# A change to a kernel

A Trainium2 kernel in Tile for eight cores. Each change is traced through the code before it is run; then its result is given, and at the end why.

## The inputs

From the reference program:

~~~python
kernel_name = 'mk_adaln_d1_jaxref_r4_b2df3d'
~~~

The reference program's inputs, by name, type and shape, before any split over the cores:

~~~text
L0_attn_x: bfloat16 [2, 2048, 256]
L0_attn_Wq: bfloat16 [256, 256]
L0_attn_bq: bfloat16 [256]
L0_attn_Aq: bfloat16 [8, 256]
L0_attn_Bq: bfloat16 [256, 8]
L0_attn_Wk: bfloat16 [256, 256]
L0_attn_bk: bfloat16 [256]
L0_attn_Ak: bfloat16 [8, 256]
L0_attn_Bk: bfloat16 [256, 8]
L0_attn_Wv: bfloat16 [256, 256]
L0_attn_bv: bfloat16 [256]
L0_attn_Av: bfloat16 [8, 256]
L0_attn_Bv: bfloat16 [256, 8]
L0_attn_Wo: bfloat16 [256, 256]
L0_attn_bo: bfloat16 [256]
L0_attn_Ao: bfloat16 [8, 256]
L0_attn_Bo: bfloat16 [256, 8]
L0_ffn_gate_w: bfloat16 [8, 256]
L0_ffn_shared_gate: bfloat16 [512, 256]
L0_ffn_shared_up: bfloat16 [512, 256]
L0_ffn_shared_down: bfloat16 [256, 512]
L0_ffn_r_gate: bfloat16 [8, 512, 256]
L0_ffn_r_up: bfloat16 [8, 512, 256]
L0_ffn_r_down: bfloat16 [8, 256, 512]
L0_c: bfloat16 [2, 256]
L0_wmod: bfloat16 [256, 1536]
~~~

## The kernel

This version passes the check below.

~~~python
import numpy as np
import concourse.bass as bass
import concourse.tile as tile
from concourse import mybir
dt = mybir.dt
AF = mybir.ActivationFunctionType
OP = mybir.AluOpType
F32, F16, BF, I32 = dt.float32, dt.float16, dt.bfloat16, dt.int32
KAPPA = 3.6
EPS = 1e-5
SQRT_MAGIC = 532487669.0
NQ = 128
FLOOR = 768
NBS = (3, 2)
def input_shard_spec():
    return {"L0_attn_x": ("core_a", None, None), "L0_c": ("core_a", None)}
def _constants():
    c = np.zeros((128, 4 * 128 + 2), np.float32)
    c[:, 0:128] = np.eye(128)
    for r in range(4):
        a = 32 * r
        c[a : a + 16, 128 + a + 16] = 1.0
        c[a : a + 16, 256 + a : 256 + a + 16] = KAPPA * KAPPA
        c[a + 16, 384 + a : 384 + a + 32] = 1.0
        c[a + 16, 512] = 1.0
        c[a + 16, 513] = -1.0
    return c.astype(mybir.dt.np(BF))
def kernel(tc: tile.TileContext, ins: dict, outs: list) -> None:
    nc = tc.nc
    P = "L0_attn_"
    x_d = ins[P + "x"]
    out_d = outs[0]
    PS = bass.MemoryType.PSUM
    ET = mybir.EngineType
    with (
        nc.allow_low_precision(reason="16-bit operands of matmuls"),
        tc.manual_schedule(),
        tc.tile_pool(name="sb", bufs=1) as sb,
        tc.tile_pool(name="pp", bufs=5) as pp,
        tc.tile_pool(name="psS", bufs=1, space=PS) as psS,
        tc.tile_pool(name="psA", bufs=1, space=PS) as psA,
        tc.tile_pool(name="psM", bufs=2, space=PS) as psM,
    ):
        wk_cm = tc.tile_pool(name="wk", bufs=2)
        wk = wk_cm.__enter__()
        pro_cm = tc.tile_pool(name="pro", bufs=1)
        pro = pro_cm.__enter__()
        cols = [0]
        cost = [0.0]
        def mm(o, lhsT, rhs, **kw):
            n = 1
            for d in rhs.shape[1:]:
                n *= d
            cols[0] += n
            cost[0] += max(67.0, n / 2.4)
            nc.tensor.matmul(o, lhsT, rhs, skip_group_check=True, **kw)
        heat = sb.tile([128, 512], BF, name="heat")
        nc.vector.memset(heat[:], 0.0)
        def warm(n):
            if n > 0:
                t = psM.tile([128, 512], F32, name="warm", tag="m")
                for _ in range(n):
                    mm(t[:], heat[:, 0:128], heat[:], start=True, stop=True)
        pid = nc.sync.partition_id()
        X = [pro.tile([128, 4, 256], BF, name=f"X{j}") for j in range(4)]
        WT = {n: pro.tile([128, 2, 256], BF, name="WT" + n) for n in "kqv"}
        Wo = pro.tile([128, 2, 256], BF, name="Wo")
        pair_of = {"k": ("kq", 0), "q": ("kq", 1), "v": ("vo", 0), "o": ("vo", 1)}
        A2, B2 = {}, {}
        for p2 in ("kq", "vo"):
            A2[p2] = pro.tile([64, 256], BF, name="A2" + p2)
            B2[p2] = pro.tile([128, 2, 2, 32], BF, name="B2" + p2)
            nc.vector.memset(B2[p2][:], 0.0)
        def load_x(j):
            src = x_d[0, bass.ds(((pid + j) % 4) * 512, 512), :]
            nc.sync.dma_start(X[j][:], src.rearrange("(t p) d -> p t d", p=128))
        def load_a(eng, n):
            p2, i = pair_of[n]
            eng.dma_start(A2[p2][32 * i : 32 * i + 8, :], ins[P + "A" + n][:, :])
        def load_b(eng, n):
            p2, i = pair_of[n]
            eng.dma_start(B2[p2][:, :, i, 0:8], ins[P + "B" + n][:, :].rearrange("(t p) c -> p t c", p=128))
        wmod = pro.tile([128, 2, 1536], BF, name="wmod")
        wm_src = ins["L0_wmod"][:, :].rearrange("(t p) c -> p t c", p=128)
        rows = {}
        for n in ("bq", "bv"):
            rows[n] = pro.tile([1, 16, 32], BF, name="row" + n)
            nc.vector.memset(rows[n][:], 0.0)
        def load_row(n):
            nc.gpsimd.dma_start(rows[n][:, :, 0:16], ins[P + n][:].rearrange("(o h d) -> o h d", o=1, d=16))
        tab = sb.tile([128, 514], BF, name="tab")
        nc.gpsimd.dma_start(tab[:], nc.inline_tensor(_constants(), name="cst_tab")[:])
        idb, s1, kmask = tab[:, 0:128], tab[:, 128:256], tab[:, 256:384]
        cc_ = pro.tile([128, 2], BF, name="cc_")
        nc.scalar.dma_start(cc_[:], ins["L0_c"][0, :].rearrange("(t p) -> p t", p=128))
        load_x(0)
        load_b(nc.scalar, "k")
        load_b(nc.scalar, "q")
        nc.scalar.preload_act_table_set("exp_and_others")
        nc.gpsimd.dma_start(wmod[:, :, 0:512], wm_src[:, :, 0:512])
        nc.sync.dma_start_transpose(WT["k"][:], ins[P + "Wk"][:, :])
        nc.sync.dma_start_transpose(WT["q"][:], ins[P + "Wq"][:, :])
        load_a(nc.gpsimd, "k")
        load_a(nc.gpsimd, "q")
        load_row("bq")
        load_b(nc.gpsimd, "v")
        load_b(nc.gpsimd, "o")
        load_a(nc.gpsimd, "v")
        load_a(nc.gpsimd, "o")
        nc.sync.dma_start_transpose(WT["v"][:], ins[P + "Wv"][:, :])
        load_x(1)
        load_x(2)
        load_x(3)
        nc.sync.dma_start(wmod[:, :, 512:1536], wm_src[:, :, 512:1536])
        nc.sync.dma_start(Wo[:], ins[P + "Wo"][:, :].rearrange("(t p) c -> p t c", p=128))
        bq_row = rows["bq"][:].rearrange("o h d -> o (h d)")
        bv_row = rows["bv"][:].rearrange("o h d -> o (h d)")
        bo_bc = pro.tile([128, 256], BF, name="bo_bc")
        gwn = pro.tile([8, 256], BF, name="gwn")
        def load_rest():
            load_row("bv")
            nc.gpsimd.dma_start(bo_bc[:], ins[P + "bo"][:].partition_broadcast(128))
            nc.gpsimd.dma_start(gwn[:], ins["L0_ffn_gate_w"][:, :])
        wgT = sb.tile([128, 2, 4608], BF, name="wgT")
        wuT = sb.tile([128, 2, 4608], BF, name="wuT")
        wdT = sb.tile([128, 4, 2304], BF, name="wdT")
        for dst, rn, sn in ((wgT, "r_gate", "shared_gate"), (wuT, "r_up", "shared_up")):
            nc.sync.dma_start_transpose(dst[:, :, 4096:4608], ins["L0_ffn_" + sn][:, :])
            nc.sync.dma_start_transpose(dst[:, :, 0:4096], ins["L0_ffn_" + rn][:, :, :].rearrange("e f h -> (e f) h"))
        nc.sync.dma_start_transpose(wdT[:, :, 2048:2304], ins["L0_ffn_shared_down"][:, :])
        nc.sync.dma_start_transpose(wdT[:, :, 0:2048], ins["L0_ffn_r_down"][:, :, :].rearrange("e h f -> (e h) f"))
        wkT = pro.tile([128, 2, 16, 32], F16, name="wkT")
        wqT = pro.tile([128, 2, 16, 32], F16, name="wqT")
        wks = pro.tile([128, 2, 16, 32], F16, name="wks", tag="wks")
        for t in (wkT, wqT, wks):
            nc.vector.memset(t[:], 0.0)
        ones = sb.tile([128, 128], BF, name="ones")
        nc.vector.memset(ones[:], 1.0)
        V = [sb.tile([128, 4, 302], BF, name=f"V{j}") for j in range(4)]
        def vh(j):
            return V[j][:, :, 0:288].rearrange("p t (h d) -> p t h d", d=18)
        def v_pad(j, eng):
            eng.memset(vh(j)[:, :, :, 16:18], 1.0)
            eng.memset(V[j][:, :, 288:302], 0.0)
        mhalf = sb.tile([128, 4], F32, name="mhalf")
        nc.gpsimd.memset(mhalf[:], -0.5)
        id16 = sb.tile([128, 128], F16, name="id16")
        nc.vector.tensor_copy(id16[:], idb)
        sgn = sb.tile([128, 2], F32, name="sgn")
        nc.vector.tensor_copy(sgn[:], tab[:, 512:514])
        kone, qneg = sgn[:, 0:1], sgn[:, 1:2]
        selF = sb.tile([128, 128], F32, name="selF")
        th = pro.tile([128, 2], F32, name="th")
        sc2 = pro.tile([128, 2], F16, name="sc2")
        sa = sb.tile([128, 2], F32, name="sa")
        ca1 = sb.tile([128, 2], F32, name="ca1")
        ca2 = sb.tile([128, 2], F32, name="ca2")
        def mod_cols(mp, ms):
            for k, m in enumerate(ms):
                for h in range(2):
                    for t in range(2):
                        nc.tensor.matmul(
                            mp[:, 2 * k + h : 2 * k + h + 1],
                            wmod[:, t, 256 * m + 128 * h : 256 * m + 128 * h + 128],
                            sc2[:, t : t + 1],
                            start=(t == 0),
                            stop=(t == 1),
                            skip_group_check=True,
                        )
        bt = {p2: pro.tile([64, 256], BF, name="bt" + p2) for p2 in ("kq", "vo")}
        def lora_bt(p2, bp):
            for t in range(2):
                mm(bp[:, 128 * t : 128 * t + 128], B2[p2][:, t].rearrange("p n r -> p (n r)"), idb, start=True, stop=True)
            nc.vector.tensor_copy(bt[p2][:], bp)
        def lora(n, o, a_t=None):
            p2, i = pair_of[n]
            rows_ = slice(32 * i, 32 * i + 8)
            for cc in range(2):
                mm(o[:, cc, :], A2[p2][rows_, 128 * cc : 128 * cc + 128], bt[p2][rows_, :], start=True, stop=True, tile_position=(32 * i, 0))
        def w_out(dst, n, o):
            nc.vector.scalar_tensor_tensor(out=dst, in0=o, scalar=2.0, in1=WT[n][:].rearrange("p c (h d) -> p c h d", d=16), op0=OP.mult, op1=OP.add)
        gm = pro.tile([128, 4, 128], F16, name="gm")
        st = pro.tile([128, 16, 6], F32, name="st")
        mv = pro.tile([128, 16, 2], F32, name="mv")
        rs = pro.tile([128, 16], F32, name="rs")
        nm = pro.tile([128, 16], F32, name="nm")
        zt = {}
        def zb(t):
            if t // 4 not in zt:
                zt[t // 4] = pro.tile([128, 4, 256], F16, name="z", bufs=2)
            return zt[t // 4][:, t % 4, :]
        hT = {0: pro.tile([128, 2, 512], F16, name="hT0")}
        def stats(t):
            nc.vector.bn_stats(st[:, t, :], X[t // 4][:, t % 4, :])
            nc.vector.bn_aggr(mv[:, t, :], st[:, t, :])
        def rstd(t0, t1):
            nc.gpsimd.tensor_scalar(out=rs[:, t0:t1], in0=mv[:, t0:t1, 1], scalar1=EPS, scalar2=None, op0=OP.add)
            nc.gpsimd.tensor_tensor(out=rs[:, t0:t1], in0=rs[:, t0:t1], in1=mhalf[:, 0 : t1 - t0], op=OP.pow)
            nc.gpsimd.tensor_scalar(out=nm[:, t0:t1], in0=mv[:, t0:t1, 0], scalar1=-1.0, scalar2=None, op0=OP.mult)
            nc.gpsimd.tensor_mul(nm[:, t0:t1], nm[:, t0:t1], rs[:, t0:t1])
        def norm(t, eng):
            xt = X[t // 4][:, t % 4, :]
            if eng == "act":
                nc.scalar.activation(zb(t), xt, AF.Identity, scale=rs[:, t : t + 1], bias=nm[:, t : t + 1])
            else:
                nc.gpsimd.tensor_scalar(
                    out=zb(t), in0=xt, scalar1=rs[:, t : t + 1], scalar2=nm[:, t : t + 1], op0=OP.mult, op1=OP.add
                )
        def flip(t, tp):
            for cc in range(2):
                nc.tensor.transpose(tp[:, cc, 128 * (t % 4) : 128 * (t % 4) + 128], zb(t)[:, 128 * cc : 128 * cc + 128], id16[:])
        def modulate(j, tp, a, b, act):
            for cc in range(2):
                if act:
                    nc.scalar.activation(hT[j][:, cc, a:b], tp[:, cc, a:b], AF.Identity, scale=ca1[:, cc : cc + 1], bias=sa[:, cc : cc + 1])
                else:
                    nc.vector.tensor_scalar(
                        out=hT[j][:, cc, a:b], in0=tp[:, cc, a:b], scalar1=ca1[:, cc : cc + 1], scalar2=sa[:, cc : cc + 1], op0=OP.mult, op1=OP.add
                    )
        kT = [[sb.tile([128, 512], F16, name=f"kT{g}_{j}") for j in range(4)] for g in range(4)]
        qT = [sb.tile([128, 4, NQ], F16, name=f"qT{c}") for c in range(4)]
        done = set()
        def hw(w, cc, g):
            return w[:, cc, 4 * g : 4 * g + 4, :].rearrange("p h d -> p (h d)")
        def proj_q(c, g0, ng):
            gs = range(g0, g0 + ng)
            qp = psM.tile([128, ng, NQ], F32, name="qp", tag="m")
            for g in gs:
                for cc in range(2):
                    mm(qp[:, g - g0, :], hw(wqT, cc, g), hT[0][:, cc, NQ * c : NQ * c + NQ], start=(cc == 0), stop=False)
                mm(qp[:, g - g0, :], bq_row[:, 128 * g : 128 * g + 128], ones[0:1, 0:NQ], start=False, stop=True)
            qq = pro.tile([128, 4 - g0, NQ], F16, name="qq", tag=f"qq{g0}")[:, 0:ng, :]
            nc.vector.tensor_scalar(out=qq, in0=qp[:], scalar1=0.25, scalar2=None, op0=OP.mult)
            yield 1
            gq = psM.tile([128, ng, NQ], F32, name="gq", tag="m")
            for g in gs:
                mm(gq[:, g - g0, :], gm[:, g, :], qq[:, g - g0, :], start=True, stop=True)
            tq = pro.tile([128, 4 - g0, NQ], BF, name="tq", tag=f"tq{g0}")[:, 0:ng, :]
            nc.vector.tensor_mul(tq, gq[:], qq)
            yield 1
            uq = psM.tile([128, ng, NQ], F32, name="uq", tag="m")
            mm(uq[:], s1, tq, start=True, stop=True)
            mr = pro.tile([128, 4 - g0, NQ], F32, name="mr", tag=f"mr{g0}")[:, 0:ng, :]
            nc.vector.tensor_scalar(
                out=mr.bitcast(I32), in0=uq[:].bitcast(I32), scalar1=0.5, scalar2=SQRT_MAGIC, op0=OP.mult, op1=OP.add
            )
            nc.vector.scalar_tensor_tensor(out=qT[c][:, g0 : g0 + ng, :], in0=mr, scalar=qneg, in1=qq, op0=OP.mult, op1=OP.add)
            done.update(("q", c, g) for g in gs)
            yield 1
        def k_mm(o, g, j):
            for cc in range(2):
                mm(o, hw(wkT, cc, g), hT[j][:, cc, :], start=(cc == 0), stop=(cc == 1))
        def k_out(o, g, j, act):
            if act:
                nc.scalar.activation(kT[g][j][:], o, AF.Identity, bias=kone)
            else:
                nc.vector.tensor_scalar(out=kT[g][j][:], in0=o, scalar1=kone, scalar2=None, op0=OP.add)
            done.add(("k", g, j))
        def proj_k(g, j):
            kp = psM.tile([128, 512], F32, name="kp", tag="m")
            k_mm(kp[:], g, j)
            k_out(kp[:], g, j, False)
            yield 1
        wvT = pro.tile([128, 2, 256], F16, name="wvT")
        def wv_prep():
            wpv = psM.tile([128, 2, 256], F32, name="wpv", tag="m")
            lora_bt("vo", wpv[0:64, 0, :])
            yield 1
            wpv = psM.tile([128, 2, 256], F32, name="wpv", tag="m")
            lora("v", wpv)
            nc.vector.scalar_tensor_tensor(out=wvT[:], in0=wpv[:], scalar=2.0, in1=WT["v"][:], op0=OP.mult, op1=OP.add)
            yield 1
        def proj_v(j):
            for t in (0, 2):
                vp = psM.tile([128, 512], F32, name="vp", tag="m")
                for i in range(2):
                    for cc in range(2):
                        mm(vp[:, 256 * i : 256 * i + 256], hT[j][:, cc, 128 * (t + i) : 128 * (t + i) + 128], wvT[:, cc, :], start=(cc == 0), stop=(cc == 1))
                nc.vector.tensor_copy(vh(j)[:, t : t + 2, :, 0:16], vp[:].rearrange("p (t h d) -> p t h d", t=2, d=16))
                yield 1
            done.add(("v", j))
        def ln(j, eng="pool"):
            t0 = 4 * j
            for t in range(t0, t0 + 4):
                stats(t)
            rstd(t0, t0 + 4)
            for t in range(t0, t0 + 4):
                norm(t, eng)
            yield 0
        def block(j):
            hT[j] = pro.tile([128, 2, 512], F16, name="hT", bufs=2)
            tp = psM.tile([128, 2, 512], F16, name="tp", tag="m", padded_shape=[128, 2, 512])
            for t in range(4 * j, 4 * j + 4):
                flip(t, tp)
            modulate(j, tp, 0, 512, False)
            yield 1
            for g in range(4):
                yield from proj_k(g, j)
            yield from proj_v(j)
        ga_bc = sb.tile([128, 256], F32, name="ga_bc")
        gb_bc = sb.tile([128, 256], F32, name="gb_bc")
        woT = sb.tile([128, 4, 256], F16, name="woT")
        xr = sb.tile([128, 4, 256], F32, name="xr")
        gwT = sb.tile([128, 2, 8], BF, name="gwT")
        sbm = sb.tile([128, 2], F32, name="sbm")
        cb1 = sb.tile([128, 2], F32, name="cb1")
        iota = sb.tile([128, 8], F32, name="iota")
        def gate_bc(dst, m, half):
            g_ = psM.tile([128, 256], F32, name="g_", tag="m")
            for t in range(2):
                mm(g_[:], sc2[:, t : t + 1].to_broadcast([128, 128]), wmod[:, t, 256 * m : 256 * m + 256], start=(t == 0), stop=(t == 1))
            gv = pro.tile([128, 256], F32, name="gv", tag="t256", bufs=3)
            nc.vector.tensor_scalar(out=gv[:], in0=g_[:], scalar1=0.5, scalar2=None, op0=OP.mult)
            sg = pro.tile([128, 256], F32, name="sg", tag="t256", bufs=3)
            one = 0.5 if half else 1.0
            nc.gpsimd.tensor_scalar(out=sg[:], in0=gv[:], scalar1=0.0, scalar2=2.0 * one, op0=OP.is_ge, op1=OP.mult)
            ng = pro.tile([128, 256], F32, name="ng", tag="t256", bufs=3)
            nc.gpsimd.tensor_scalar(out=ng[:], in0=gv[:], scalar1=-1.0, scalar2=0.25, op0=OP.mult, op1=OP.max)
            nc.vector.tensor_tensor(out=ng[:], in0=gv[:], in1=ng[:], op=OP.max)
            nc.vector.scalar_tensor_tensor(out=dst[:], in0=sg[:], scalar=-one, in1=ng[:], op0=OP.add, op1=OP.mult)
        def late():
            for e in range(8):
                nc.gpsimd.memset(iota[:, e : e + 1], float(e))
            Wop = pro.tile([128, 2, 16, 32], BF, name="Wop", tag="wks")
            nc.gpsimd.memset(Wop[:], 0.0)
            nc.gpsimd.tensor_copy(Wop[:, :, :, 0:16], Wo[:].rearrange("p t (h d) -> p t h d", d=16))
            Aop = pro.tile([64, 16, 32], BF, name="Aop")
            nc.gpsimd.memset(Aop[:], 0.0)
            nc.gpsimd.tensor_copy(Aop[32:40, :, 0:16], A2["vo"][32:40, :].rearrange("p (h d) -> p h d", d=16))
            bto = pro.tile([64, 256], BF, name="bto")
            nc.gpsimd.tensor_scalar(out=bto[32:40, :], in0=bt["vo"][32:40, :], scalar1=2.0, scalar2=None, op0=OP.mult)
            mp2 = psM.tile([128, 512], F32, name="mp2", tag="m")
            mod_cols(mp2[:, 0:4], (3, 4))
            nc.vector.tensor_scalar(out=sbm[:], in0=mp2[:, 0:2], scalar1=0.5, scalar2=None, op0=OP.mult)
            nc.vector.tensor_scalar(out=cb1[:], in0=mp2[:, 2:4], scalar1=0.5, scalar2=1.0, op0=OP.mult, op1=OP.add)
            yield 1
            gate_bc(ga_bc, 2, False)
            yield 1
            gate_bc(gb_bc, 5, True)
            yield 1
            for g0 in (0, 2):
                op_ = psM.tile([128, 2, 256], F32, name="op_", tag="m")
                for g in (g0, g0 + 1):
                    for ot in range(2):
                        o = op_[:, g - g0, 128 * ot : 128 * ot + 128]
                        mm(o, Wop[:, ot, 4 * g : 4 * g + 4, :].rearrange("p h d -> p (h d)"), idb, start=True, stop=False)
                        mm(
                            o, Aop[32:40, 4 * g : 4 * g + 4, :].rearrange("p h d -> p (h d)"), bto[32:40, 128 * ot : 128 * ot + 128],
                            start=False, stop=True, tile_position=(32, 0),
                        )
                nc.vector.tensor_mul(woT[:, g0 : g0 + 2, :], op_[:], ga_bc[:].rearrange("p (o c) -> p o c", o=1).to_broadcast([128, 2, 256]))
                yield 1
            bvp = psM.tile([128, 4], F32, name="bvp", tag="m")
            for g in range(4):
                mm(bvp[:, g : g + 1], bv_row[:, 128 * g : 128 * g + 128], ones[0:1, 0:1], start=True, stop=True)
            bvc = pro.tile([128, 4], F16, name="bvc")
            nc.vector.tensor_copy(bvc[:], bvp[:])
            yield 1
            bop = psM.tile([128, 256], F32, name="bop", tag="m")
            for g in range(4):
                mm(bop[:], bvc[:, g : g + 1].to_broadcast([128, 128]), woT[:, g, :], start=(g == 0), stop=(g == 3))
            gbo = pro.tile([128, 256], F32, name="gbo", tag="t256", bufs=3)
            gb1 = pro.tile([128, 256], F32, name="gb1", tag="t256", bufs=3)
            nc.gpsimd.tensor_mul(gb1[:], ga_bc[:], bo_bc[:])
            nc.vector.tensor_add(gbo[:], gb1[:], bop[:])
            for t in range(4):
                nc.gpsimd.tensor_add(xr[:, t, :], X[0][:, t, :], gbo[:])
            yield 1
            gwp = psM.tile([128, 2, 8], BF, name="gwp", tag="m")
            for cc in range(2):
                nc.tensor.transpose(gwp[:, cc, :], gwn[:, 128 * cc : 128 * cc + 128], idb[0:8, 0:8])
            nc.vector.tensor_copy(gwT[:], gwp[:])
            yield 1
        bg = []
        fins = []
        held = [False]
        now = [0]
        ready = {}
        def piece(force):
            while True:
                queue = None
                for q in ([bg] if held[0] else [fins, bg]):
                    if q and (force or ready.get(id(q[0]), 0) <= now[0]):
                        queue = q
                        break
                if queue is None:
                    return False
                gen = queue[0]
                try:
                    tok = next(gen)
                    held[0] = tok == "held"
                    ready[id(gen)] = now[0] + (0 if held[0] else tok)
                    return True
                except StopIteration:
                    queue.pop(0)
                    held[0] = False
                    if not fins and not bg:
                        return False
        def fill(budget):
            now[0] += 1
            c0, n0 = cost[0], cols[0]
            while cost[0] - c0 < budget and piece(False):
                pass
            warm((FLOOR - (cols[0] - n0) + 511) // 512)
        def need(key):
            while key not in done:
                assert piece(True), key
        def drain():
            while piece(True):
                pass
        ov = out_d[:, :, :].rearrange("b (i k p) d -> p (b i) k d", i=4, k=4, p=128)
        def gather(c, mine, wk):
            every = wk.tile([128, 8, 256], BF, name="every", bufs=1)
            with tc.collective(replica_groups=[list(range(8))], shared_outs=[every[:]], sems=1) as cc:
                (recv,) = cc.sems
                cc.remote_dma_broadcast_einops(every[:], mine[:], remote_sem=recv, repeat="R p f -> S p R f")
                cc.wait_inc(recv, 16, acquire=[every[:]])
            for h in range(2):
                eng = nc.scalar if h and c == 3 else nc.sync
                eng.dma_start(ov[:, 4 * h : 4 * h + 4, c, :], every[:, 4 * h : 4 * h + 4, :])
        wide_i = [0]
        def post(c, On, wk, wide):
            nq = NQ
            def ptile(shape, dtype, name):
                if wide:
                    n = int(np.prod(shape[1:]))
                    esz = 2 if dtype in (F16, BF) else 4
                    k = wide_i[0] = (wide_i[0] + 1) % 4
                    if k < 2:
                        t = psS.tile([128, NBS[k] * 2048 // esz], dtype, name=name, tag=f"S{k}")
                    else:
                        t = psM.tile([128, 2048 // esz], dtype, name=name, tag="m")
                    ap = t[0 : shape[0], 0:n]
                    if len(shape) == 3:
                        ap = ap.rearrange("p (a b) -> p a b", a=shape[1])
                    return ap
                return psM.tile(shape, dtype, name=name, tag="m")[:]
            ap = ptile([128, 256], F32, "ap")
            for g in range(4):
                mm(ap, On[g][:], woT[:, g, :], start=(g == 0), stop=(g == 3))
            x1 = wk.tile([128, 256], F32, name="x1")
            nc.vector.tensor_add(x1[:], ap, xr[:, c, :])
            s2 = wk.tile([128, 6], F32, name="s2")
            m2 = wk.tile([128, 2], F32, name="m2")
            r2 = wk.tile([128, 1], F32, name="r2")
            nc.vector.bn_stats(s2[:], x1[:])
            nc.vector.bn_aggr(m2[:], s2[:])
            v2 = wk.tile([128, 1], F32, name="v2")
            nc.vector.tensor_scalar(out=v2[:], in0=m2[:, 1:2], scalar1=EPS, scalar2=None, op0=OP.add)
            nc.gpsimd.tensor_tensor(out=r2[:], in0=v2[:], in1=mhalf[:, 0:1], op=OP.pow)
            z2 = wk.tile([128, 256], F16, name="z2")
            nc.vector.tensor_scalar(out=z2[:], in0=x1[:], scalar1=m2[:, 0:1], scalar2=r2[:, 0:1], op0=OP.subtract, op1=OP.mult)
            yield 3
            tp2 = ptile([128, 2, 128], F16, "tp2")
            h2T = wk.tile([128, 2, nq], F16, name="h2T")
            for cc in range(2):
                nc.tensor.transpose(tp2[:, cc, :], z2[:, 128 * cc : 128 * cc + 128], id16[:])
            for cc in range(2):
                nc.vector.tensor_scalar(
                    out=h2T[:, cc, :], in0=tp2[:, cc, :], scalar1=cb1[:, cc : cc + 1], scalar2=sbm[:, cc : cc + 1], op0=OP.mult, op1=OP.add
                )
            yield 1
            lp = ptile([128, 8], F32, "lp")
            for cc in range(2):
                mm(lp, h2T[:, cc, :], gwT[:, cc, :], start=(cc == 0), stop=(cc == 1))
            lg = wk.tile([128, 8], F32, name="lg")
            nc.vector.tensor_copy(lg[:], lp)
            m8 = wk.tile([128, 8], F32, name="m8")
            nc.vector.max(m8[:], lg[:])
            i8 = wk.tile([128, 8], dt.uint32, name="i8")
            nc.vector.max_index(i8[:], m8[:], lg[:])
            i1 = wk.tile([128, 1], F32, name="i1")
            nc.vector.tensor_copy(i1[:], i8[:, 0:1])
            w9 = wk.tile([128, 9], F16, name="w9")
            nc.vector.tensor_scalar(out=w9[:, 0:8], in0=iota[:], scalar1=i1[:, 0:1], scalar2=None, op0=OP.is_equal)
            sg1 = wk.tile([128, 1], F32, name="sg1")
            nc.scalar.activation(sg1[:], m8[:, 0:1], AF.Tanh, scale=0.5)
            nc.vector.tensor_scalar(out=w9[:, 8:9], in0=sg1[:], scalar1=0.5, scalar2=0.5, op0=OP.mult, op1=OP.add)
            yield 1
            Ar = wk.tile([128, 4, nq], BF, name="Ar")
            As = wk.tile([128, 4, nq], BF, name="As")
            def silu(gu, Ad, f0):
                if wide:
                    g_, u_ = gu[:, 0:2, :], gu[:, 2:4, :]
                else:
                    gc = wk.tile([128, 4, nq], F32, name="gc")
                    nc.vector.tensor_copy(gc[:], gu)
                    g_, u_ = gc[:, 0:2, :], gc[:, 2:4, :]
                t_ = wk.tile([128, 2, nq], F32, name="t_")
                nc.scalar.activation(t_[:], g_, AF.Tanh, scale=0.5)
                gs = wk.tile([128, 2, nq], F32, name="gs")
                if not wide:
                    yield 1 if Ad is As else 2
                nc.vector.scalar_tensor_tensor(out=gs[:], in0=t_[:], scalar=1.0, in1=g_, op0=OP.add, op1=OP.mult)
                nc.vector.tensor_mul(Ad[:, f0 : f0 + 2, :], gs[:], u_)
                if wide:
                    yield 1
            for f0 in (0, 2):
                gu = ptile([128, 4, nq], F32, "gu")
                for k, wt in ((0, wgT), (1, wuT)):
                    for ft in (f0, f0 + 1):
                        for cc in range(2):
                            mm(
                                gu[:, 2 * k + ft - f0, :], wt[:, cc, 4096 + 128 * ft : 4096 + 128 * ft + 128], h2T[:, cc, :],
                                start=(cc == 0), stop=(cc == 1),
                            )
                yield from silu(gu, As, f0)
            M = wk.tile([128, 9, nq], F16, name="M")
            order = [8] + list(range(8))
            for e0 in range(0, 9, 4):
                es = order[e0 : e0 + 4]
                bp_ = ptile([128, 4, nq], F32, "bp_")
                for k, e in enumerate(es):
                    mm(bp_[:, k, :], w9[:, e : e + 1].to_broadcast([128, 128]), id16[:], start=True, stop=True)
                if e0 == 0:
                    nc.vector.tensor_copy(M[:, 8, :], bp_[:, 0, :])
                    nc.vector.tensor_copy(M[:, 0:3, :], bp_[:, 1:4, :])
                else:
                    nc.vector.tensor_copy(M[:, es[0] : es[-1] + 1, :], bp_[:, 0 : len(es), :])
                yield 1
            xs = wk.tile([128, 2, nq], F16, name="xs")
            nc.vector.tensor_mul(xs[:], h2T[:], M[:, 8:9, :].to_broadcast([128, 2, nq]))
            xe = wk.tile([128, 8, 2, nq], F16, name="xe", bufs=1)
            for e in range(8):
                nc.vector.tensor_mul(xe[:, e], xs[:], M[:, e : e + 1, :].to_broadcast([128, 2, nq]))
                if e == 3:
                    yield 1
            for f0 in (0, 2):
                gu = ptile([128, 4, nq], F32, "gu")
                for k, wt in ((0, wgT), (1, wuT)):
                    for ft in (f0, f0 + 1):
                        for e in range(8):
                            for cc in range(2):
                                mm(
                                    gu[:, 2 * k + ft - f0, :], wt[:, cc, 512 * e + 128 * ft : 512 * e + 128 * ft + 128], xe[:, e, cc, :],
                                    start=(e == 0 and cc == 0), stop=(e == 7 and cc == 1),
                                )
                            if e % 4 == 3:
                                yield "held"
                yield from silu(gu, Ar, f0)
            Ae = wk.tile([128, 8, 4, nq], BF, name="Ae", bufs=1)
            for e in range(8):
                nc.vector.tensor_mul(Ae[:, e], Ar[:], M[:, e : e + 1, :].to_broadcast([128, 4, nq]))
                if e == 3:
                    yield 2
            yp = ptile([128, 256], F32, "yp")
            for ft in range(4):
                mm(yp, As[:, ft, :], wdT[:, ft, 2048:2304], start=(ft == 0), stop=False)
            for e in range(8):
                for ft in range(4):
                    mm(yp, Ae[:, e, ft, :], wdT[:, ft, 256 * e : 256 * e + 256], start=False, stop=(e == 7 and ft == 3))
                yield "held"
            t1 = wk.tile([128, 256], F32, name="t1")
            nc.vector.tensor_mul(t1[:], yp, gb_bc[:])
            mine = wk.tile([128, 256], BF, name="mine")
            nc.vector.tensor_add(mine[:], t1[:], x1[:])
            gather(c, mine, wk)
            yield 1
        pend = []
        parity = [1]
        LAG = 2
        def attend(c, units, wk, av, On, budget):
            def finish(g):
                osb = wk.tile([128, NQ], F32, name="osb", bufs=3)
                nc.vector.tensor_copy(osb[:], av[:, g, :])
                yield 1
                dp = psM.tile([128, NQ], F32, name="dp", tag="m")
                mm(dp[:], selF[:], osb[:], start=True, stop=True)
                cols[0] += 3 * NQ
                rec = wk.tile([128, NQ], F32, name="rec")
                nc.vector.reciprocal(rec[:], dp[:])
                on = wk.tile([128, NQ], F16, name="on", bufs=8)
                nc.vector.tensor_mul(on[:], osb[:], rec[:])
                On[g] = on
                yield 1
            seen = set()
            def flush(quad):
                g, j = quad[0][0], quad[0][1]
                need(("v", j))
                for kk in range(4):
                    for (g, j, r, Pt, n) in quad:
                        first = r not in seen if c == 0 else (j == 0 and kk == 0)
                        seen.add(r)
                        nc.tensor.matmul(
                            av[32 * r : 32 * r + 32, g, :],
                            V[j][:, kk, 18 * (4 * g + r) : 18 * (4 * g + r) + 32],
                            Pt[:, n, kk * NQ : (kk + 1) * NQ],
                            start=first,
                            stop=(j == 3 and kk == 3),
                            tile_position=(0, 32 * r),
                            skip_group_check=True,
                        )
                if j == 3:
                    f = finish(g)
                    ready[id(f)] = now[0] + next(f)
                    fins.append(f)
            i = 0
            while i < len(units):
                par = parity[0] = 1 - parity[0]
                us = units[i : i + NBS[par]]
                i += len(us)
                for (g, j, r) in us:
                    need(("q", c, g))
                    need(("k", g, j))
                S = psS.tile([128, NBS[par], 512], F32, name="S", tag=f"S{par}")
                for kk in range(4):
                    for n, (g, j, r) in enumerate(us):
                        nc.tensor.matmul(
                            S[:, n, kk * NQ : (kk + 1) * NQ],
                            kT[g][j][32 * r : 32 * r + 17, kk * 128 : (kk + 1) * 128],
                            qT[c][32 * r : 32 * r + 17, g, :],
                            start=True,
                            stop=True,
                            tile_position=(32 * r, 0),
                            skip_group_check=True,
                        )
                Pt = pp.tile([128, NBS[par], 512], BF, name="Pt", tag=f"P{par}", bufs=3 - par)
                nc.scalar.activation(Pt[:, 0 : len(us), :], S[:, 0 : len(us), :], AF.Exp)
                for n, (g, j, r) in enumerate(us):
                    if r == 0:
                        pend.append((flush, []))
                    pend[-1][1].append((g, j, r, Pt, n))
                    age[len(pend) and id(pend[-1][1])] = now[0]
                while pend and len(pend[0][1]) == 4 and age[id(pend[0][1])] <= now[0] - 2:
                    f, quad = pend.pop(0)
                    f(quad)
                fill(budget)
        age = {}
        T1 = psS.tile([128, 3, 512], F32, name="T1", tag="S0")
        T2 = psS.tile([128, 2, 512], F32, name="T2", tag="S1")
        tp0 = psA.tile([128, 2, 512], F16, name="tp0", tag="av", padded_shape=[128, 2, 512])
        wpk = T1[:, 1, :].rearrange("p (c o) -> p c o", c=2)
        wpq = T1[:, 2, :].rearrange("p (c o) -> p c o", c=2)
        warm(10)
        nc.scalar.activation(th[:], cc_[:], AF.Tanh, scale=0.5)
        nc.vector.scalar_tensor_tensor(out=sc2[:], in0=th[:], scalar=1.0, in1=cc_[:], op0=OP.add, op1=OP.mult)
        stats(0)
        v0 = pro.tile([128, 1], F32, name="v0")
        nc.vector.tensor_scalar(out=v0[:], in0=mv[:, 0, 1:2], scalar1=EPS, scalar2=None, op0=OP.add)
        nc.gpsimd.tensor_tensor(out=rs[:, 0:1], in0=v0[:], in1=mhalf[:, 0:1], op=OP.pow)
        lora_bt("kq", T1[0:64, 0, 0:256])
        lora("k", wpk)
        stats(1)
        lora("q", wpq)
        warm(2)
        w_out(wkT[:, :, :, 0:16], "k", wpk.rearrange("p c (h d) -> p c h d", d=16))
        mod_cols(T2[:, 1, :], (0, 1))
        nc.vector.tensor_scalar(out=zb(0), in0=X[0][:, 0, :], scalar1=mv[:, 0, 0:1], scalar2=rs[:, 0:1], op0=OP.subtract, op1=OP.mult)
        w_out(wqT[:, :, :, 0:16], "q", wpq.rearrange("p c (h d) -> p c h d", d=16))
        nc.vector.tensor_scalar(out=ca1[:], in0=T2[:, 1, 2:4], scalar1=0.5, scalar2=1.0, op0=OP.mult, op1=OP.add)
        nc.vector.tensor_scalar(out=sa[:], in0=T2[:, 1, 0:2], scalar1=0.5, scalar2=None, op0=OP.mult)
        nc.vector.tensor_mul(ca2[:], ca1[:], ca1[:])
        for cc in range(2):
            nc.scalar.activation(wks[:, cc, :, 0:16], wkT[:, cc, :, 0:16], AF.Copy, scale=ca2[:, cc : cc + 1])
        stats(2)
        stats(3)
        rstd(1, 4)
        warm(3)
        flip(0, tp0)
        warm(1)
        modulate(0, tp0, 0, 128, False)
        gp = T2[:, 0, :].rearrange("p (g m) -> p g m", g=4)
        qa, qb = proj_q(0, 0, 2), proj_q(0, 2, 2)
        for g in range(4):
            for cc in range(2):
                mm(gp[:, g, :], hw(wkT, cc, g), hw(wks, cc, g), start=(cc == 0), stop=(cc == 1))
        for t in range(1, 4):
            norm(t, "act")
        next(qa)
        warm(1)
        nc.vector.tensor_mul(gm[:], gp, kmask.rearrange("p (o m) -> p o m", o=1).to_broadcast([128, 4, 128]))
        for t in range(1, 4):
            flip(t, tp0)
        modulate(0, tp0, 128, 512, True)
        next(qa)
        next(qb)
        next(qa)
        T3 = psS.tile([128, 2, 512], F32, name="T3", tag="S1")
        for g in range(2):
            k_mm(T3[:, g, :], g, 0)
        k_out(T3[:, 0, :], 0, 0, True)
        k_out(T3[:, 1, :], 1, 0, True)
        next(qb)
        next(qb)
        v_pad(0, nc.gpsimd)
        wv = wv_prep()
        next(wv)
        for _ in ln(1):
            pass
        next(wv)
        nc.gpsimd.tensor_copy(selF[:], tab[:, 384:512])
        v_pad(1, nc.gpsimd)
        def pads():
            load_rest()
            v_pad(2, nc.gpsimd)
            v_pad(3, nc.gpsimd)
            yield 0
        late_gen = late()
        bg.extend(
            [proj_k(2, 0), proj_k(3, 0), proj_v(0), ln(2), block(1), pads(), ln(3), block(2), block(3), proj_q(1, 0, 4), late_gen]
        )
        by_block = [(g, j, r) for j in range(4) for g in range(4) for r in range(4)]
        by_group = [(g, j, r) for g in range(4) for j in range(4) for r in range(4)]
        for c in range(4):
            av = psA.tile([128, 4, NQ], F32, name="av", tag="av")
            On = {}
            if c == 0:
                attend(0, by_block, wk, av, On, 800.0)
            else:
                attend(c, by_group, wk, av, On, 650.0)
            while pend:
                f, quad = pend.pop(0)
                f(quad)
            if c == 0:
                bg.extend([proj_q(2, 0, 4), proj_q(3, 0, 4), post(c, On, wk, False)])
            else:
                bg.append(post(c, On, wk, c == 3))
        drain()
        pro_cm.__exit__(None, None, None)
        wk_cm.__exit__(None, None, None)
~~~

## The check

Each version is built for the chip and then run in the instruction-level simulator with its race detector on. The run must end, and the outputs must be finite and agree with the reference within bounds. A version can fail by a data race, a semaphore race, a deadlock, NaN or inf, wrong values, a read of memory that it has not written, or a refusal by the build. The simulator fills memory that was never written with NaN and refuses most reads of bytes that still belong to an earlier tile. Tile gives a tile its slot at its first write; tiles of one tag take their slots in the order in which the code first writes them, while other ready work may be reordered; a deadlock over slots is found when the kernel is built. The race detector takes semaphore waits and drains, with what follows from them, as order. Queue order serves between TensorE's matmuls and transposes, except in the row-tile case below; on another engine it does not order a compute instruction's write after an earlier compute instruction's read, whatever the distance. It also counts as data races, when nothing orders them, two engines on one PSUM bank and 32-partition quadrant, reads included; two matmuls from different row tiles of one tiling mode into one bank and quadrant; and two Pool instructions in which different Q7 cores both read or both write the same 16 partitions, the cores being counted from each operand's start partition. A wait on an engine's compute instruction covers its earlier compute instructions. Most reads of SBUF or PSUM bytes last written under another tensor's name are refused, padding included.

## Change 1, to the kernel above

~~~diff
--- before.py
+++ after.py
@@ -10,7 +10,7 @@
 EPS = 1e-5
 SQRT_MAGIC = 532487669.0
 NQ = 128
-FLOOR = 768
+FLOOR = 2048
 NBS = (3, 2)
 def input_shard_spec():
     return {"L0_attn_x": ("core_a", None, None), "L0_c": ("core_a", None)}
@@ -52,15 +52,16 @@
             for d in rhs.shape[1:]:
                 n *= d
             cols[0] += n
-            cost[0] += max(67.0, n / 2.4)
+            cost[0] += n / 1.95
             nc.tensor.matmul(o, lhsT, rhs, skip_group_check=True, **kw)
-        heat = sb.tile([128, 512], BF, name="heat")
+        heat = sb.tile([128, 128], BF, name="heat")
         nc.vector.memset(heat[:], 0.0)
         def warm(n):
             if n > 0:
-                t = psM.tile([128, 512], F32, name="warm", tag="m")
+                t = psM.tile([128, 4, 128], F32, name="warm", tag="m")
+                many = heat[:].rearrange("p (o m) -> p o m", o=1).to_broadcast([128, 4, 128])
                 for _ in range(n):
-                    mm(t[:], heat[:, 0:128], heat[:], start=True, stop=True)
+                    mm(t[:], heat[:], many, start=True, stop=True)
         pid = nc.sync.partition_id()
         X = [pro.tile([128, 4, 256], BF, name=f"X{j}") for j in range(4)]
         WT = {n: pro.tile([128, 2, 256], BF, name="WT" + n) for n in "kqv"}
@@ -396,11 +397,13 @@
                     held[0] = False
                     if not fins and not bg:
                         return False
-        def fill(budget):
-            now[0] += 1
+        owed = [0.0]
+        def fill(left, base):
+            budget = max(base, owed[0] / max(left, 0.7))
             c0, n0 = cost[0], cols[0]
             while cost[0] - c0 < budget and piece(False):
                 pass
+            owed[0] -= cost[0] - c0
             warm((FLOOR - (cols[0] - n0) + 511) // 512)
         def need(key):
             while key not in done:
@@ -614,17 +617,20 @@
                             tile_position=(32 * r, 0),
                             skip_group_check=True,
                         )
-                Pt = pp.tile([128, NBS[par], 512], BF, name="Pt", tag=f"P{par}", bufs=3 - par)
+                Pt = pp.tile([128, NBS[par], 512], BF, name="Pt", tag=f"P{par}", bufs=3)
                 nc.scalar.activation(Pt[:, 0 : len(us), :], S[:, 0 : len(us), :], AF.Exp)
                 for n, (g, j, r) in enumerate(us):
                     if r == 0:
                         pend.append((flush, []))
                     pend[-1][1].append((g, j, r, Pt, n))
                     age[len(pend) and id(pend[-1][1])] = now[0]
-                while pend and len(pend[0][1]) == 4 and age[id(pend[0][1])] <= now[0] - 2:
-                    f, quad = pend.pop(0)
-                    f(quad)
-                fill(budget)
+                now[0] += 1
+                if par == 0:
+                    fill((len(units) - i) / 5.0, budget)
+                else:
+                    while pend and len(pend[0][1]) == 4 and age[id(pend[0][1])] <= now[0] - 3:
+                        f, quad = pend.pop(0)
+                        f(quad)
         age = {}
         T1 = psS.tile([128, 3, 512], F32, name="T1", tag="S0")
         T2 = psS.tile([128, 2, 512], F32, name="T2", tag="S1")
@@ -705,16 +711,18 @@
             av = psA.tile([128, 4, NQ], F32, name="av", tag="av")
             On = {}
             if c == 0:
-                attend(0, by_block, wk, av, On, 800.0)
+                attend(0, by_block, wk, av, On, 1600.0)
             else:
-                attend(c, by_group, wk, av, On, 650.0)
+                attend(c, by_group, wk, av, On, 800.0)
             while pend:
                 f, quad = pend.pop(0)
                 f(quad)
             if c == 0:
                 bg.extend([proj_q(2, 0, 4), proj_q(3, 0, 4), post(c, On, wk, False)])
+                owed[0] = 24000.0
             else:
                 bg.append(post(c, On, wk, c == 3))
+                owed[0] = max(owed[0], 0.0) + 17500.0
         drain()
         pro_cm.__exit__(None, None, None)
         wk_cm.__exit__(None, None, None)
~~~

### Trace

**Step 1, hunks in order.**
- `FLOOR` 768 → 2048: up to four filler matmuls per `warm`, all into one `m` tile.
- `cost` is now n/1.95. `heat` shrinks to [128,128] and is read through a zero-step [128,4,128] view; the `warm` tile is [128,4,128] F32, one bank as before.
- `fill(left, base)` takes its budget from `owed` and no longer advances `now`.
- `Pt`: tag P0 keeps 3 slots and P1 goes from 2 to 3. `now[0] += 1` moves into `attend`; `fill` runs at par 0 only, flushes at par 1 only, with `- 3`.
- Base budgets are 1600 and 800; `owed` is set after each `c`.

**Step 2, the new operand.** Is `many` legal as a moving operand? `heat[:].rearrange("p (o m) -> p o m", o=1).to_broadcast([128, 4, 128])` keeps the partition in dim 0 and gives [0,4],[1,128] after it, 512 columns. That meets the 512-column limit for a moving operand that the Trainium skill states in "TensorE: Matmul & The Clock Gate". The output is 512 F32 = 2048 B, one bank. `mm` counts 4·128 = 512 columns. Both operands are bytes written by `nc.vector.memset(heat[:], 0.0)` before `warm(10)`. No unwritten byte is touched.

**Step 3, SBUF space.** P1 grows by 2·512·2 = 2048 B and `heat` shrinks by 768 B, net +1280 B. The total is large, so it is added with 32 B padding.
- sb: heat 256, tab 1056, wgT/wuT/wdT 55296, ones 256, V 9728, mhalf 32, id16 256, sgn 32, selF 512, sa/ca1/ca2 96, kT 16384, qT 4096, ga/gb 2048, woT 2048, xr 4096, gwT 32, sbm/cb1 64, iota 32: 96320.
- pp: 3·3072 + 3·2048 = 15360.
- wk: every 4096, x1 2048, ten small tags 640, z2 1024, h2T 1024, Ar and As 4096, gc 4096, t_ and gs 4096, M 4608, xs 1024, xe 4096, Ae 8192, t1 2048, mine 1024, osb 1536, rec 1024, on 2048: 46720.
- pro: X 8192, WT 3072, Wo 1024, A2 1024, B2 512, wmod 6144, rows 2048, cc_ 32, bo_bc and gwn 1024, wkT/wqT/wks 6144, th/sc2 64, bt 1024, gm 1024, st/mv/rs/nm 640, z 4096, hT0 2048, hT 4096, qq 1536, tq 1536, mr 3072, wvT 1024, t256 3072, Aop 1024, bto 512, bvc/v0 64: 54048.

The sum is 212448 B. The page "SBUF — State Buffer" gives 224 − 16, about 208 KiB, usable, so about 400 B remain. With the old `heat` it would be 213216 B, over the limit; the shrink pays for the slot. Allocations that the builder makes for itself are not printed.

**Step 4, do pending quads hold `Pt` slots too long?** Units after steps 0..9: 3, 5, 8, 10, 13, 15, 18, 20, 23, 25. Quads q0..q4 get ages 1, 2, 4, 6, 7, repeating every 8 steps. At step s, `now` is already s+1, so the test means age ≤ s−2, at odd s: q0 flushes at s3, q1 s5, q2 s7, q3 and q4 s9.
- P0 tiles recur after 6 steps: s0 (q0) is free at s3, used s6; s2 (q1) s5, used s8; s4 (q2, q3) s9, used s10; s6 s9, used s12.
- P1: s1 (q0, q1) s5, used s7; s3 (q2) s7, used s9; s5 (q3) s9, used s11; s7 s9, used s13.
- Middle: s12 holds units 30–32 (q7, q8); q8 has age 14, flushes s17, and the slot is wanted at s18.
- End: 26 steps; s25 carries unit 63 alone, and the loop after `attend` flushes q15. The next `c` starts at par 0 with nothing pending.

Every flush precedes the exp that needs the slot. With only two P1 slots, s5 would wait for a flush that follows it in the code at s5.

**Step 5, does `osb` (3 slots) overflow in c=0?** q12 (age 20) flushes at s23, q13 and q14 (ages 22, 23) at s25, q15 after the loop. The s24 `fill` runs `fins` first and finishes group 0, so at most three are live. At c=1 s0, `need(("q",1,g))` forces the other three out through `fins`. Later `c` finish one group per about 6.4 steps.

**Step 6, does halving the fills let `on` (8 slots) run dry?** A token of 1 lets one piece of `bg[0]` run per fill, now 13 fills per `c`.
- c=1: `late` has eight pieces at s0..s14; `proj_q(2)` s16, s18, s20; `proj_q(3)` s22, s24.
- c=2: `proj_q(3)` ends at s0; `post(0)` emits its `ap` matmuls at s2, releasing c=0's four `on`. The first `on` of c=2 follows q3's flush at s9, so s10.
- `post(0)` goes on at s6, 8, 10, 12, 14, 16, 18, 20, the first Ar `gu` at s22 and the second at s24.
- c=3: Ae at s0, yp and gather at s2, then at s4 `post(0)` ends and `post(1)` emits `ap`. The first `on` of c=3 comes at s10, so its slot is free.

`need` for q of c=2 and c=3 is met by then.

**Step 7, held pieces.** An Ar `gu` piece costs about 525, eight of them 4200. `owed` by c=2 is roughly 18000 + 17500 and `left` is 1.2 at s22, so the held run ends inside one fill, and `held[0]` is clear when `fins` is next polled. If a fill did stop there, `gu` would hold one `m` slot and `warm` the other. `max(left, 0.7)` keeps the divisor at 0.7 or more.

**Step 8, numbers and banks.** `first` depends on quad order only; `pend` remains first-in first-out, so each start matmul precedes its group's others. The order of `bg` and thus of hT, z, wks and t256 reuse is unchanged. `post(1)`'s tail, `post(2)` and `post(3)` run in `drain()`, after all S tiles; the wide tiles there reuse S0/S1 under the same tags, with Tile's own waits.

**Step 9, weighing.** No fault was found. The riskiest new access is the P0 exp at s10, whose slot is released by the flush at s9, closed by `age[id(pend[0][1])] <= now[0] - 3` with `now` already advanced. Next is the space, about 400 B, closed by `heat = sb.tile([128, 128], BF, name="heat")`. The forecast is a pass, with residual doubt on space and on `on` release.

Verdict before the run: it passes the check (chance of passing: 85 in 100).

### Result

The version passed the check.

## Why change 1 passed

A near version deadlocked:

~~~text
concourse.bass_interp.DeadlockException: Deadlock detected!
Tile on_3241 (needed by I-3242, InstTensorTensor from kernel.py::573) is waiting for a slot of tag 'on' (without tag= or offset=, a tile's tag is its name) of pool 'wk' (bufs=8); all of that tag's slots are held by on_1595, on_1765, on_1950, on_2097, on_2380, on_2565, on_2744, on_2939.
If the tiles on a line above must be live at the same time, raise bufs= for their tag or give some of them another tag.
Core 0, ins I-3243, InstTensorTensor from kernel.py::543 deadlocked waiting for instruction I-3242, InstTensorTensor from kernel.py::573 to start in instruction I-3243
[cut]
~~~

From that version to this one:

~~~diff
--- before.py
+++ after.py
@@ -398,8 +398,11 @@
                     if not fins and not bg:
                         return False
-        def fill(budget):
+        owed = [0.0]
+        def fill(left, base):
+            budget = max(base, owed[0] / max(left, 0.7))
             c0, n0 = cost[0], cols[0]
             while cost[0] - c0 < budget and piece(False):
                 pass
+            owed[0] -= cost[0] - c0
             warm((FLOOR - (cols[0] - n0) + 511) // 512)
         def need(key):
@@ -624,5 +627,5 @@
                 now[0] += 1
                 if par == 0:
-                    fill(budget)
+                    fill((len(units) - i) / 5.0, budget)
                 else:
                     while pend and len(pend[0][1]) == 4 and age[id(pend[0][1])] <= now[0] - 3:
@@ -711,5 +714,5 @@
                 attend(0, by_block, wk, av, On, 1600.0)
             else:
-                attend(c, by_group, wk, av, On, 1350.0)
+                attend(c, by_group, wk, av, On, 800.0)
             while pend:
                 f, quad = pend.pop(0)
@@ -717,6 +720,8 @@
             if c == 0:
                 bg.extend([proj_q(2, 0, 4), proj_q(3, 0, 4), post(c, On, wk, False)])
+                owed[0] = 24000.0
             else:
                 bg.append(post(c, On, wk, c == 3))
+                owed[0] = max(owed[0], 0.0) + 17500.0
         drain()
         pro_cm.__exit__(None, None, None)
~~~

The easiest break was the `on` tag, `bufs=8`. A slot comes free only when `post` emits `mm(ap, On[g][:], woT[:, g, :], ...)`, and `post(1)` cannot start until `post(0)` ends. So it is enough that `post(1)`'s `ap` is written before c=3's first `on`, at s10.

The near version's message fits that point. Counting lines, kernel.py::573 is the `on` multiply, and ::543, the next instruction I-3243, is `nc.vector.tensor_mul(Ae[:, e], ...)`. `post(0)` was therefore past its own `ap`, and the eight held tiles are likely those of c=1 and c=2.

With a flat 1350, each fill takes three held pieces of about 525. Each Ar `gu` needs eight. By hand the first spans s22, s24 and c=3's s0, the second s2, s4 and s6, and `Ae` comes at s8 and s10. At s10 `fins` goes first and asks for a ninth `on`.

Here `budget = max(base, owed[0] / max(left, 0.7))` is about 28500 at s22, so each `gu` ends in one fill, at s22 and s24. `post(1)`'s `ap` then comes at c=3's s6, before s10. The slot rule comes from the message; the schedule comes from the code.

On a chip. No chip run of this version is shown, and a pass in the simulator leaves that open.

The trace in hindsight. The forecast was right. Step 6 decided it and found the right tag, but two of its times are false. "yp and gather at s2" is false: `yp` costs 36 matmuls of about 131, some 4730, against a budget near 43200/11.2, about 3850. Seven of the eight held pieces run at s2; the last piece and the gather run at s4. "at s4 `post(0)` ends and `post(1)` emits `ap`" is therefore s6, still before s10.

Step 7's one-fill claim holds for both Ar `gu` runs but was not tested on `yp`. Its "roughly 18000" recounts to about 19300. Step 9 ranked the P0 exp first; the near version broke on `on`. The pass settles the doubts about space and `on` release for the build.

To carry over. When background work is paced by a cost budget and some pieces are "held", walk each held run against that fill's budget, and check that the reader that releases a bounded tag is written before the next tile of the tag.
